# Moving the diagonal-block loads of a Chebyshev graph kernel from the scalar queue to the gpsimd queue

A Trainium2 kernel in raw Bass, reviewed for correctness before it was run.

## The reference

~~~python
import numpy as np
import jax
import jax.numpy as jnp
def _softmax(x, axis=-1):
    return jax.nn.softmax(x, axis=axis)
def _gelu(x):
    return jax.nn.gelu(x, approximate=True)
def _silu(x):
    return jax.nn.silu(x)
def _sigmoid(x):
    return jax.nn.sigmoid(x)
def _layernorm(x, axis=-1, eps=1e-05):
    m = jnp.mean(x, axis=axis, keepdims=True)
    v = jnp.var(x, axis=axis, keepdims=True)
    return (x - m) / jnp.sqrt(v + eps)
def _scatter_add(tgt, idx, src, axis=0):
    return tgt.at[idx].add(src)
def _segment_sum(src, seg, n):
    return jax.ops.segment_sum(src, seg, n)
kernel_name = 'mk_adj_resnorm_d2_adj_r2_2051e1'
def setup_inputs(seed: int=0):
    np.random.seed(seed)
    _w = jnp.asarray
    def _rec_inputs():
        import jax
        import jax.numpy as jnp
        _gk = jax.random.key(seed)
        x = -0.000929 + 1 * jax.random.normal(jax.random.fold_in(_gk, 1), (8192, 64), jnp.float32)
        _a = jax.random.bernoulli(jax.random.fold_in(_gk, 2), 0.000976562, (8192, 8192))
        _a = jnp.logical_or(_a, jnp.swapaxes(_a, -1, -2))
        _a = jnp.logical_or(_a, jnp.eye(8192, dtype=bool))
        _af = _a.astype(jnp.float32)
        _af = _af * jax.random.uniform(jax.random.fold_in(_gk, 3), (8192, 8192), jnp.float32, 0.05, 0.0423436)
        adj = _af
        return (x, adj)
    x, adj = _rec_inputs()
    def _L0_gnn_setup():
        import jax, jax.numpy as jnp
        import numpy as np
        N, F_IN, F_OUT, K = (8192, 64, 64, 3)
        key = jax.random.key(seed)
        k1, k2, k3, k4 = jax.random.split(key, 4)
        x = jax.random.normal(k1, (N, F_IN), dtype=jnp.float32)
        L_tilde = jax.random.normal(k2, (N, N), dtype=jnp.float32) / np.float32(np.sqrt(N))
        stdv = 1.0 / np.sqrt(F_OUT)
        weights = jax.random.uniform(k3, (K + 1, F_IN, F_OUT), dtype=jnp.float32, minval=-stdv, maxval=stdv)
        bias = jax.random.uniform(k4, (F_OUT,), dtype=jnp.float32, minval=-stdv, maxval=stdv)
        return {'x': x, 'L_tilde': L_tilde, 'weights': weights, 'bias': bias}
    _L0_gnn_all = _L0_gnn_setup()
    _L0_gnn_in = {k: v for k, v in _L0_gnn_all.items() if k in ('weights', 'bias')}
    del _L0_gnn_all
    def _L1_gnn_setup():
        import jax, jax.numpy as jnp
        import numpy as np
        N = 5000
        DIM = 64
        F_CONST = 1.0
        B_CONST = 0.1
        R_CONST = 0.01
        key = jax.random.key(seed)
        k1, k2 = jax.random.split(key)
        t = jnp.zeros((1,), dtype=jnp.float32)
        x = jax.random.uniform(k1, (N, DIM), dtype=jnp.float32)
        A = jax.random.uniform(k2, (N, N), dtype=jnp.float32)
        return {'t': t, 'x': x, 'A': A}
    _L1_gnn_all = _L1_gnn_setup()
    _L1_gnn_in = {k: v for k, v in _L1_gnn_all.items() if k in ('t',)}
    del _L1_gnn_all
    return {'x': x, 'adj': adj, 'L0_gnn_weights': _L0_gnn_in['weights'], 'L0_gnn_bias': _L0_gnn_in['bias'], 'L1_gnn_t': _L1_gnn_in['t']}
def reference(x, adj, L0_gnn_weights, L0_gnn_bias, L1_gnn_t):
    import jax
    import jax.numpy as jnp
    def _L0_gnn_ref(x, L_tilde, weights, bias):
        import jax, jax.numpy as jnp
        import numpy as np
        N, F_IN, F_OUT, K = (8192, 64, 64, 3)
        T_prev = x
        out = T_prev @ weights[0]
        T_curr = L_tilde @ x
        out = out + T_curr @ weights[1]
        for k in range(2, K + 1):
            T_next = 2.0 * (L_tilde @ T_curr) - T_prev
            out = out + T_next @ weights[k]
            T_prev, T_curr = (T_curr, T_next)
        return out + bias
    def _L1_gnn_ref(t, x, A):
        import jax, jax.numpy as jnp
        import numpy as np
        N = 5000
        DIM = 64
        F_CONST = 1.0
        B_CONST = 0.1
        R_CONST = 0.01
        Ax = A @ x
        outer = R_CONST * jnp.sum(x * Ax, axis=1, keepdims=True)
        return F_CONST - B_CONST * x - outer
    x = _layernorm(x + _L0_gnn_ref(x, adj, L0_gnn_weights, L0_gnn_bias), axis=-1)
    x = _layernorm(x + _L1_gnn_ref(L1_gnn_t, x, adj), axis=-1)
    return x
_drawn_inputs = setup_inputs
def setup_inputs(seed=0):
    import zlib
    import numpy as np
    out = dict(_drawn_inputs(seed))
    spreads = {}
    factors = {}
    for name, (base, spread) in spreads.items():
        noise = np.random.default_rng([zlib.crc32(name.encode()), seed]).standard_normal(out[name].shape)
        drawn = base * np.exp(spread * noise) if base else spread * noise
        out[name] = jnp.asarray(drawn.astype(out[name].dtype))
    for name, factor in factors.items():
        out[name] = (out[name] * factor).astype(out[name].dtype)
    return out
~~~

## The kernel before

This version passed the check below.

~~~python
from contextlib import ExitStack
import concourse.bass as bass
from concourse import mybir
P = 128
ALU = mybir.AluOpType
F32 = mybir.dt.float32
F32R = mybir.dt.float32r
ACT = mybir.ActivationFunctionType
AX_X = mybir.AxisListType.X
SLOTS = 4
CUT = (0, 6, 9, 9)
TURN, STEPS = 2, (1, 0, 3, 3)
SHORT = 4
SPREAD = 3
OWED_STEPS = STEPS[3]
EPS = 1e-5
F_CONST, B_CONST, R_CONST = 1.0, 0.1, 0.01
DOWN, UP2, DOWN3, LAST = range(4)
NOW = (0, 1, 0, 1)
DIAGONAL = (DOWN, DOWN3)
SPLIT_HALVES = (2, 2, 2, 1)
ORDER = ((0, 1, 2, 3),) * 3 + ((2, 3, 0, 1),)
class Row:
    def __init__(self, sweep, r, n, before, store=None):
        self.sweep, self.r, self.n, self.before = sweep, r, n, before
        self.store = store
        self.postpone, self.owed = False, None
        self.diagonal = sweep in DIAGONAL
        latest = n if isinstance(n, int) else CUT[sweep]
        if sweep != LAST:
            latest = max(0, latest - 1)
        steps = STEPS[before[0]] if before else 0
        turn = 1 if sweep != LAST and latest < SHORT else TURN
        self.turn_at = min(turn, latest)
        self.work_at = tuple(min(turn + 1 + k, latest) for k in range(steps))
        self.close_at = min(turn + 1 + steps, latest)
        self.use_at = min(self.close_at + 1, latest) if sweep != LAST else self.close_at
        self.keep_at = self.use_at if before and sweep != LAST and self.close_at != self.use_at else None
        urgent = sweep != LAST and self.close_at == latest and isinstance(n, int) and n > 0
        self.round_first = urgent or (sweep == LAST and isinstance(n, int) and n < CUT[LAST])
        self.diagonal_at = latest if urgent and sweep == DOWN3 else None
        self.split_first = urgent and sweep == UP2
def rows(eng, nb):
    yield Row(DOWN, 0, nb - 1, None)
    with eng.Fori(1, nb) as r:
        yield Row(DOWN, r, nb - 1, (DOWN, r - 1))
    before = (DOWN, nb - 1)
    for n in range(CUT[UP2]):
        yield Row(UP2, nb - 1 - n, n, before)
        before = (UP2, nb - 1 - n)
    with eng.Fori(CUT[UP2], nb) as n:
        yield Row(UP2, (nb - 1) - n, n, (UP2, nb - n))
    before = (UP2, 0)
    for n in range(CUT[DOWN3]):
        yield Row(DOWN3, n, n, before)
        before = (DOWN3, n)
    with eng.Fori(CUT[DOWN3], nb - 1) as n:
        yield Row(DOWN3, n, n, (DOWN3, n - 1))
    yield Row(DOWN3, nb - 1, nb - 1, (DOWN3, nb - 2))
    before, store, owed = (DOWN3, nb - 1), None, None
    for index, r in enumerate(last_head(nb) + [SPREAD]):
        row = Row(LAST, r, (nb - 1) - r, before, store)
        row.owed = owed
        if row.n < SPREAD:
            row.postpone, row.work_at, row.close_at = True, (), None
        owed = (before, store, 3 * nb + index) if row.postpone else None
        yield row
        store = before[1] if before[0] == LAST else None
        before = (LAST, r)
    yield Row(LAST, SPREAD + 1, (nb - 2) - SPREAD, (LAST, SPREAD), store)
    with eng.Fori(SPREAD + 2, nb - CUT[LAST]) as r:
        yield Row(LAST, r, (nb - 1) - r, (LAST, r - 1), r - 2)
    for n in range(CUT[LAST] - 1, SPREAD - 1, -1):
        yield Row(LAST, nb - 1 - n, n, (LAST, nb - 2 - n), nb - 3 - n)
def last_head(nb):
    return [r for k in range(SPREAD) for r in (k, nb - 1 - k)]
def blocks(eng, row):
    first = max(2, row.use_at + 1)
    if isinstance(row.n, int) and row.n <= first:
        yield from range(max(row.n, row.use_at + 1))
        return
    yield from range(first)
    with eng.Fori(first, row.n) as k:
        yield k
def at(k, position):
    return isinstance(k, int) and isinstance(position, int) and k == position
def column(row, k, nb):
    if row.sweep == DOWN:
        return (row.r + 1 + k) % nb
    if row.sweep == UP2:
        return (nb - 1) - k
    if row.sweep == DOWN3:
        return k
    return row.r + 1 + k
class Count:
    def __init__(self, eng, name, top, start=0):
        self.eng, self.top = eng, top
        self.reg = eng.alloc_register(name)
        eng.reg_mov(self.reg, start)
    def value(self):
        return self.eng.snap(self.reg, min_val=0, max_val=self.top)
    def add(self, by=1):
        self.eng.reg_add(self.reg, self.reg, by)
def chebyshev_program(nc: bass.Bass, a_blocks, x_rows, x_cols, weights, bias, out):
    nb, _, _, _, wide = a_blocks.shape
    tiles = wide // P
    half = tiles // 2
    feat = x_cols.shape[0]
    off_diagonal = nb * (nb - 1)
    assert feat == 64 and wide == 512 and (off_diagonal // 2) % SLOTS == 0
    before_last = off_diagonal * 2 + 2 * nb
    many = 4 * nb * nb * tiles
    last_row = nb - 1 - SPREAD
    with ExitStack() as ctx:
        def sb(name, shape, dtype=F32):
            return ctx.enter_context(nc.sbuf_tensor(name, shape, dtype))
        def psum(name, shape):
            return ctx.enter_context(nc.psum_tensor(name, shape, F32))
        def sem(name):
            return ctx.enter_context(nc.semaphore(name))
        a_ring = sb("a_ring", [P, SLOTS, tiles * wide])
        a_diag = sb("a_diag", [P, 2, tiles * wide])
        a_high = sb("a_high", [P, 2, tiles * wide], F32R)
        a_low = sb("a_low", [P, 2, tiles * wide], F32R)
        operand = sb("operand", [P, nb, tiles, 2, 2, feat], F32R)
        staged = sb("staged", [P, tiles, 2, 2 * feat], F32R)
        staged_again = sb("staged_again", [P, tiles, 2, feat])
        staged_last = sb("staged_last", [P, half, 2, feat])
        cols = sb("cols", [P, nb, wide])
        natural = sb("natural", [P, nb, tiles, feat])
        turn_in = sb("turn_in", [P, wide])
        zero = sb("zero", [P, P])
        bias_all = sb("bias_all", [P, feat])
        turn_w = sb("turn_w", [P, 4, P])
        h = sb("h", [P, tiles, feat])
        sq = sb("sq", [P, tiles, feat])
        stat = sb("stat", [P, 2, tiles])
        eps = sb("eps", [P, 1])
        acc = psum("acc", [P, 2, wide])
        turned = psum("turned", [P, tiles, P])
        s_x = [sem(f"s_x{c}") for c in range(4)]
        s_const = sem("s_const")
        s_ident = sem("s_ident")
        s_opinit = sem("s_opinit")
        s_slot = [sem(f"s_slot{i}") for i in range(SLOTS)]
        s_landed = sem("s_landed")
        s_diag = sem("s_diag")
        s_high = sem("s_high")
        s_low = sem("s_low")
        s_high_d = sem("s_high_d")
        s_low_d = sem("s_low_d")
        s_staged_a = sem("s_staged_a")
        s_staged_p = sem("s_staged_p")
        s_tile = sem("s_tile")
        s_again_in = sem("s_again_in")
        s_again = sem("s_again")
        s_zeroed = sem("s_zeroed")
        s_turnin = sem("s_turnin")
        s_turned = sem("s_turned")
        s_result = sem("s_result")
        s_bank = sem("s_bank")
        s_var = sem("s_var")
        s_std = sem("s_std")
        s_out = sem("s_out")
        def staging(sweep, col, t):
            if sweep == LAST:
                return (staged[:, t, 0].rearrange("p (a f) -> p a f", a=2),
                        operand[:, col, t, :, NOW[LAST], :])
            return (staged[:, t].rearrange("p a f -> p (a f)"),
                    operand[:, col, t].rearrange("p a s f -> p (a s f)"))
        block = ctx.enter_context(nc.Block())
        @block.sync
        def _(sp):
            quads = Count(sp, "quads", many)
            former = Count(sp, "former", many)
            former_last = Count(sp, "former_last", many)
            row_at, col_at, edge = (sp.alloc_register(name) for name in ("row_at", "col_at", "edge"))
            sp.reg_mov(row_at, 0)
            sp.reg_mov(col_at, 1)
            def step(sweep):
                if sweep == DOWN:
                    sp.reg_add(col_at, col_at, 1)
                    sp.reg_alu(col_at, col_at, nb, op=ALU.mod)
                    sp.reg_alu(edge, col_at, row_at, op=ALU.is_equal)
                    sp.reg_add(row_at, row_at, edge)
                    sp.reg_add(col_at, col_at, edge)
                    sp.reg_add(col_at, col_at, edge)
                    sp.reg_alu(col_at, col_at, nb, op=ALU.mod)
                elif sweep == UP2:
                    sp.reg_alu(col_at, col_at, 1, op=ALU.subtract)
                    sp.reg_alu(edge, col_at, row_at, op=ALU.is_equal)
                    sp.reg_alu(row_at, row_at, edge, op=ALU.subtract)
                    sp.reg_alu(row_at, row_at, 0, op=ALU.max)
                    sp.reg_alu(edge, edge, nb, op=ALU.mult)
                    sp.reg_alu(col_at, col_at, edge, op=ALU.max)
                    sp.reg_alu(col_at, col_at, nb - 1, op=ALU.min)
                elif sweep == DOWN3:
                    sp.reg_add(col_at, col_at, 1)
                    sp.reg_alu(edge, col_at, row_at, op=ALU.is_equal)
                    sp.reg_add(row_at, row_at, edge)
                    sp.reg_alu(edge, edge, -nb, op=ALU.mult)
                    sp.reg_add(col_at, col_at, edge)
                    sp.reg_alu(col_at, col_at, 0, op=ALU.max)
                else:
                    sp.reg_add(col_at, col_at, 1)
                    sp.reg_alu(edge, col_at, nb, op=ALU.is_equal)
                    sp.reg_add(row_at, row_at, edge)
                    sp.reg_alu(col_at, col_at, nb, op=ALU.mod)
                    sp.reg_alu(edge, edge, row_at, op=ALU.mult)
                    sp.reg_add(col_at, col_at, edge)
                    sp.reg_alu(edge, edge, 1, op=ALU.min)
                    sp.reg_add(col_at, col_at, edge)
            def quad(sweep, first=False, by_tensor=False, places=None):
                q, f = quads.value(), (former_last if by_tensor else former).value()
                for s in range(SLOTS):
                    if not first or s == SLOTS - 1:
                        oldest = (s + 1) % SLOTS
                        sp.wait_ge(s_slot[oldest], 16 * (q if oldest else q + 1))
                        sp.sem_inc(s_landed, 1)
                    if by_tensor:
                        sp.wait_ge(s_tile, f * (SLOTS * tiles) + ((before_last + s) * tiles + half + 1))
                    elif not first:
                        sp.wait_ge(s_low, f * (SLOTS * 2) + (s + 1) * 2)
                    if places:
                        r, c = places[s]
                    else:
                        r = sp.snap(row_at, min_val=0, max_val=nb - 1)
                        c = sp.snap(col_at, min_val=0, max_val=nb - 1)
                    sp.dma_start(a_ring[:, s, :],
                                 a_blocks[r, c].rearrange("p t i -> p (t i)")).then_inc(s_slot[s], 16)
                    if not places:
                        step(sweep)
                quads.add()
                if by_tensor:
                    former_last.add()
                elif not first:
                    former.add()
            quad(DOWN, first=True)
            with sp.Fori(1, off_diagonal // SLOTS) as _q:
                quad(DOWN)
            triangle = off_diagonal // 2 // SLOTS
            for sweep, start in ((UP2, (nb - 2, nb - 1)), (DOWN3, (1, 0))):
                sp.reg_mov(row_at, start[0])
                sp.reg_mov(col_at, start[1])
                with sp.Fori(0, triangle) as _q:
                    quad(sweep)
            places = [(r, c) for r in last_head(nb) for c in range(r + 1, nb)]
            rest = -len(places) % SLOTS
            places += [(SPREAD, SPREAD + 1 + k) for k in range(rest)]
            for q in range(0, len(places), SLOTS):
                quad(LAST, by_tensor=q > 0, places=places[q:q + SLOTS])
            sp.reg_mov(row_at, SPREAD)
            sp.reg_mov(col_at, SPREAD + 1 + rest)
            with sp.Fori(len(places) // SLOTS, triangle) as _q:
                quad(LAST, by_tensor=True)
            for s in range(1, SLOTS):
                sp.wait_ge(s_slot[s], 16 * (off_diagonal // SLOTS + 3 * triangle))
                sp.sem_inc(s_landed, 1)
            sp.wait_ge(s_out, 16 * nb)
        @block.scalar
        def _(act):
            def load_diagonal(r, place):
                act.dma_start(a_diag[:, place, :], a_blocks[r, r].rearrange("p t i -> p (t i)")
                              ).then_inc(s_diag, 16)
            for c in range(4):
                part = slice(c * nb // 4, (c + 1) * nb // 4)
                act.dma_start(natural[:, part], x_rows[:, part]).then_inc(s_x[c], 16)
            act.dma_start(cols[feat:P], x_cols.rearrange("f (b i) -> f b i", i=wide)).then_inc(s_const, 16)
            load_diagonal(0, 0)
            act.dma_start(bias_all[:, :], bias.rearrange("(a f) -> a f", a=1).broadcast_to([P, feat])
                          ).then_inc(s_const, 16)
            act.wait_ge(s_ident, 5)
            act.dma_start(turn_w[0:feat, 0, 0:feat], weights[1]).then_inc(s_const, 16)
            act.dma_start(turn_w[feat:P, 0, 0:feat], weights[0]).then_inc(s_const, 16)
            act.dma_start(turn_w[0:feat, 2, 0:feat], weights[3]).then_inc(s_const, 16)
            act.dma_start(turn_w[feat:P, 2, 0:feat], weights[2]).then_inc(s_const, 16)
            total = Count(act, "total", many)
            ring = Count(act, "ring", many)
            slot_no = Count(act, "slot_no", SLOTS - 1)
            loads = Count(act, "loads", many)
            agains = Count(act, "agains", many)
            closed = Count(act, "closed", many)
            norms = Count(act, "norms", many)
            freed = Count(act, "freed", many)
            tile_freed = Count(act, "tile_freed", many)
            col_at = act.alloc_register("col_at")
            handled = [0]
            owed = []
            def round_block(sweep, source, ready, done):
                high = a_high[:, total.value() % 2, :]
                for g in range(SPLIT_HALVES[sweep]):
                    if handled[0] >= 2:
                        act.wait_ge(s_tile, freed.value() + (ORDER[sweep].index((g + 1) * half - 1) + 1))
                    if g == 0:
                        act.wait_ge(*ready())
                    part = slice(g * half * wide, (g + 1) * half * wide)
                    act.activation(high[:, part], source[:, part], ACT.Copy).then_inc(done, 1)
                if handled[0] >= 2:
                    freed.add(tiles)
            def stage(sweep):
                col = act.snap(col_at, min_val=0, max_val=nb - 1)
                for t in range(half):
                    if handled[0] >= 1:
                        act.wait_ge(s_tile, tile_freed.value() + (ORDER[sweep].index(t) + 1))
                    place, source = staging(sweep, col, t)
                    act.activation(place, source, ACT.Copy).then_inc(s_staged_a, 1)
                if handled[0] >= 1:
                    tile_freed.add(tiles)
                total.add()
                handled[0] += 1
            def deviation():
                norms.add()
                act.wait_ge(s_var, norms.value())
                act.activation(stat[:, 1, :], stat[:, 1, :], ACT.Sqrt, scale=1.0 / feat, bias=eps[:, 0:1]
                               ).then_inc(s_std, 1)
            def store(r, count):
                act.wait_ge(s_result, count)
                act.dma_start(out[r], natural[:, r]).then_inc(s_out, 16)
            def handle_diagonal(row):
                place = loads.value() % 2
                loads.add()
                count = loads.value()
                round_block(row.sweep, a_diag[:, place, :], lambda: (s_diag, count * 16), s_high_d)
                act.reg_mov(col_at, row.r)
                stage(row.sweep)
            def wait_for_result():
                act.wait_ge(s_result, closed.value())
            for row in rows(act, nb):
                for k in blocks(act, row):
                    needs_deviation = at(k, row.close_at) and row.before and row.before[0] in (DOWN3, LAST)
                    if needs_deviation and not (row.round_first and not at(k, row.n)):
                        deviation()
                    if row.owed and at(k, OWED_STEPS):
                        deviation()
                        if row.owed[1] is not None:
                            store(row.owed[1], closed.value())
                        closed.add()
                    use = at(k, row.use_at) and row.before and not row.postpone
                    if use and row.store is not None:
                        store(row.store, closed.value())
                    if use:
                        closed.add()
                    if at(k, row.n):
                        if use and row.before[0] != LAST:
                            wait_for_result()
                        break
                    if at(k, row.diagonal_at):
                        handle_diagonal(row)
                    if handled[0] == 0:
                        act.wait_ge(s_opinit, 1)
                    slot = slot_no.value()
                    round_block(row.sweep, a_ring[:, slot, :], lambda: (s_landed, ring.value() + 1), s_high)
                    if owed:
                        agains.add()
                        act.wait_ge(s_again, agains.value())
                        load_diagonal(owed.pop(), loads.value() % 2)
                    if needs_deviation and row.round_first:
                        deviation()
                    if use and row.before[0] != LAST:
                        wait_for_result()
                    act.reg_mov(col_at, column(row, k, nb))
                    stage(row.sweep)
                    ring.add()
                    slot_no.add()
                    act.reg_alu(slot_no.reg, slot_no.reg, SLOTS, op=ALU.mod)
                if row.diagonal:
                    if row.diagonal_at is None:
                        handle_diagonal(row)
                    if row.diagonal_at is not None:
                        owed[:] = [row.r + 1]
                    elif not (row.sweep == DOWN3 and at(row.r, nb - 1)):
                        act.reg_mov(col_at, (row.r + 1) % nb)
                        if row.before and row.before[0] in DIAGONAL:
                            agains.add()
                            act.wait_ge(s_again, agains.value())
                        elif row.before:
                            agains.add()
                            act.wait_ge(s_again, nb)
                        load_diagonal(act.snap(col_at, min_val=0, max_val=nb - 1), loads.value() % 2)
            deviation()
            store(last_row - 1, 4 * nb - 1)
            store(last_row, 4 * nb)
        @block.gpsimd
        def _(pool):
            nc.gpsimd.memset(zero[:], 0.0)
            nc.gpsimd.memset(eps[:], EPS)
            nc.gpsimd.memset(staged_again[:], 0.0)
            nc.gpsimd.memset(staged_last[:], 0.0)
            nc.gpsimd.memset(turn_w[:], 0.0).then_inc(s_ident, 1)
            pool.wait_ge(s_ident, 1)
            for kind, sides in ((DOWN, (0,)), (UP2, (1,)), (LAST, (0, 1))):
                for side in sides:
                    rows_of_side = slice(side * feat, (side + 1) * feat)
                    nc.gpsimd.affine_select(out=turn_w[rows_of_side, kind, feat:P],
                                            in_=turn_w[rows_of_side, kind, feat:P],
                                            compare_op=ALU.not_equal, fill=1.0, base=0,
                                            pattern=[[-1, feat]], channel_multiplier=1).then_inc(s_ident, 1)
            closed = Count(pool, "closed", many)
            tile_freed = Count(pool, "tile_freed", many)
            col_at = pool.alloc_register("col_at")
            handled = [0]
            pool.wait_ge(s_ident, 5)
            pool.wait_ge(s_opinit, 1)
            def wait_for_result():
                pool.wait_ge(s_result, closed.value())
            def stage(sweep):
                col = pool.snap(col_at, min_val=0, max_val=nb - 1)
                for t in range(half, tiles):
                    if handled[0] >= 1:
                        pool.wait_ge(s_tile, tile_freed.value() + (ORDER[sweep].index(t) + 1))
                    if sweep == LAST:
                        place, source = staged_last[:, t - half, 1, :], natural[:, col, t, :]
                    else:
                        place, source = staging(sweep, col, t)
                    nc.gpsimd.tensor_copy(place, source).then_inc(s_staged_p, 1)
                if handled[0] >= 1:
                    tile_freed.add(tiles)
                handled[0] += 1
            for row in rows(pool, nb):
                for k in blocks(pool, row):
                    if at(k, row.use_at) and row.before:
                        closed.add()
                    if at(k, row.n):
                        break
                    if at(k, row.diagonal_at):
                        pool.reg_mov(col_at, row.r)
                        stage(row.sweep)
                    pool.reg_mov(col_at, column(row, k, nb))
                    if at(k, row.use_at) and row.before and row.before[0] != LAST:
                        wait_for_result()
                    stage(row.sweep)
                if row.diagonal and row.diagonal_at is None:
                    pool.reg_mov(col_at, row.r)
                    if at(row.n, 0) and row.before:
                        wait_for_result()
                    stage(row.sweep)
        @block.tensor
        def _(pe):
            total = Count(pe, "total", many)
            slot_no = Count(pe, "slot_no", SLOTS - 1)
            blocks_landed = Count(pe, "blocks_landed", many, start=off_diagonal * 2)
            ring = Count(pe, "ring", many)
            diag = Count(pe, "diag", many)
            agains = Count(pe, "agains", many)
            row_no = Count(pe, "row_no", many)
            banks = Count(pe, "banks", many, start=1)
            def multiply(sweep, bank, start, on_diagonal=False):
                x = total.value()
                high, low = a_high[:, x % 2, :], a_low[:, x % 2, :]
                count, split = (diag, s_low_d) if on_diagonal else (ring, s_low)
                y = count.value()
                if sweep == LAST:
                    pe.wait_ge(s_landed, blocks_landed.value() + 1)
                    blocks_landed.add()
                for t in ORDER[sweep]:
                    g = t // half
                    if t % half == 0 and g < SPLIT_HALVES[sweep]:
                        pe.wait_ge(split, y + (g + 1))
                    pe.wait_ge(s_staged_a if t < half else s_staged_p, x * half + (t % half + 1))
                    part = slice(t * wide, (t + 1) * wide)
                    if g < SPLIT_HALVES[sweep]:
                        passes = [(staged[:, t, 0, :], high[:, part]), (staged[:, t, 0, :], low[:, part]),
                                  (staged[:, t, 1, :], high[:, part])]
                        if sweep == LAST:
                            passes.pop()
                    else:
                        passes = [(staged_last[:, t - half].rearrange("p s f -> p (s f)"),
                                   a_ring[:, slot_no.value(), part])]
                    for n, (stationary, moving) in enumerate(passes):
                        last = nc.tensor.matmul(acc[:, bank, :], stationary, moving,
                                                start=start and t == ORDER[sweep][0] and n == 0, stop=False,
                                                skip_group_check=True)
                    last.then_inc(s_tile, 1)
                total.add()
                count.add(SPLIT_HALVES[sweep])
                if not on_diagonal:
                    slot_no.add()
                    pe.reg_alu(slot_no.reg, slot_no.reg, SLOTS, op=ALU.mod)
            def multiply_again(bank):
                place = agains.value() % 2
                agains.add()
                pe.wait_ge(s_again_in, agains.value())
                for t in range(tiles):
                    last = nc.tensor.matmul(acc[:, bank, :], staged_again[:, t].rearrange("p s f -> p (s f)"),
                                            a_diag[:, place, t * wide:(t + 1) * wide],
                                            start=False, stop=False, skip_group_check=True)
                last.then_inc(s_again, 1)
            def turn(sweep, number):
                pe.wait_ge(s_turnin, number)
                part = {DOWN: slice(0, P), DOWN3: slice(0, feat)}.get(sweep, slice(feat, P))
                for t in range(tiles):
                    last = nc.tensor.matmul(turned[:, t, part], turn_in[:, t * P:(t + 1) * P],
                                            turn_w[:, sweep, part], start=True, stop=True)
                last.then_inc(s_turned, 1)
            for row in rows(pe, nb):
                number = row_no.value()
                bank, bank_before = number % 2, (number + 1) % 2
                if row.before:
                    if not (row.before[0] == LAST and not at(row.before[1], 0)):
                        pe.wait_ge(s_bank, banks.value())
                    banks.add()
                for k in blocks(pe, row):
                    if at(k, row.turn_at) and row.before:
                        turn(row.before[0], number)
                    if at(k, row.diagonal_at):
                        multiply(row.sweep, bank, at(k, 0), on_diagonal=True)
                    if at(k, row.close_at) and row.before and row.before[0] in DIAGONAL:
                        multiply_again(bank_before)
                    if at(k, row.n):
                        break
                    multiply(row.sweep, bank, at(k, 0) and row.diagonal_at != 0)
                if row.diagonal and row.diagonal_at is None:
                    multiply(row.sweep, bank, at(row.n, 0), on_diagonal=True)
                elif at(row.n, 0):
                    for t in range(tiles):
                        last = nc.tensor.matmul(acc[:, bank, t * P:(t + 1) * P], zero[:], zero[:], start=True,
                                                stop=False, skip_group_check=True)
                    last.then_inc(s_zeroed, 1)
                row_no.add()
            turn(LAST, 4 * nb)
        @block.vector
        def _(dve):
            nc.vector.memset(operand[:, :, :, :, 1, :].bitcast(F32), 0.0)
            for c in range(4):
                part = slice(c * nb // 4, (c + 1) * nb // 4)
                dve.wait_ge(s_x[c], 16)
                nc.vector.tensor_copy(operand[:, part, :, 0, 0, :], natural[:, part])
                dve.drain()
                last = nc.vector.tensor_tensor(operand[:, part, :, 1, 0, :], natural[:, part],
                                               operand[:, part, :, 0, 0, :], ALU.subtract)
            last.then_inc(s_opinit, 1)
            dve.sem_inc(s_bank, 1)
            total = Count(dve, "total", many)
            ring = Count(dve, "ring", many)
            slot_no = Count(dve, "slot_no", SLOTS - 1)
            diag = Count(dve, "diag", many)
            loads = Count(dve, "loads", many)
            agains = Count(dve, "agains", many)
            row_no = Count(dve, "row_no", many)
            norms = Count(dve, "norms", many)
            halves = (slice(0, feat), slice(feat, P))
            def split_block(sweep, source, count, ready, done):
                x, y = total.value(), count.value()
                for g in range(SPLIT_HALVES[sweep]):
                    part = slice(g * half * wide, (g + 1) * half * wide)
                    dve.wait_ge(ready, y + (g + 1))
                    nc.vector.tensor_tensor(a_low[:, x % 2, part], source[:, part],
                                            a_high[:, x % 2, part], ALU.subtract).then_inc(done, 1)
                total.add()
                count.add(SPLIT_HALVES[sweep])
            def take_mean():
                nc.vector.tensor_reduce(out=stat[:, 0, :], in_=h[:], op=ALU.add, axis=AX_X)
                dve.drain()
            def center():
                nc.vector.scalar_tensor_tensor(out=h[:],
                                               in0=stat[:, 0, :].unsqueeze(2).broadcast_to([P, tiles, feat]),
                                               scalar=-1.0 / feat, in1=h[:], op0=ALU.mult, op1=ALU.add)
                dve.drain()
            def square():
                nc.vector.tensor_tensor(sq[:], h[:], h[:], ALU.mult)
                dve.drain()
                nc.vector.tensor_reduce(out=stat[:, 1, :], in_=sq[:], op=ALU.add, axis=AX_X
                                        ).then_inc(s_var, 1)
                norms.add()
            def normalise(r):
                dve.wait_ge(s_std, norms.value())
                nc.vector.reciprocal(stat[:, 0, :], stat[:, 1, :])
                dve.drain()
                return nc.vector.tensor_tensor(natural[:, r], h[:],
                                               stat[:, 0, :].unsqueeze(2).broadcast_to([P, tiles, feat]),
                                               ALU.mult)
            def gather_result(sweep, r, bank, sums, count):
                now = NOW[sweep]
                mine, other = halves[now], halves[1 - now]
                if sweep in DIAGONAL:
                    nc.vector.tensor_copy(turn_in[other], cols[other, r])
                dve.wait_ge(sums, count)
                if sweep == DOWN:
                    nc.vector.tensor_copy(turn_in[mine], acc[mine, bank]).then_inc(s_turnin, 1)
                elif sweep == LAST:
                    nc.vector.tensor_copy(turn_in[other], acc[other, bank])
                    nc.vector.tensor_tensor(turn_in[mine], acc[mine, bank], cols[mine, r], ALU.add
                                            ).then_inc(s_turnin, 1)
                else:
                    nc.vector.scalar_tensor_tensor(out=turn_in[mine], in0=acc[mine, bank], scalar=2.0,
                                                   in1=cols[mine, r], op0=ALU.mult, op1=ALU.add
                                                   ).then_inc(s_turnin, 1)
            def clear_operand(r):
                nc.vector.tensor_copy(operand[:, r, :, :, 1, :],
                                      zero[:, 0:feat].unsqueeze(1).unsqueeze(1).broadcast_to([P, tiles, 2, feat]))
            def store_operand(r, side, value):
                nc.vector.tensor_copy(operand[:, r, :, 0, side, :], value)
                dve.drain()
                return nc.vector.tensor_tensor(operand[:, r, :, 1, side, :], value,
                                               operand[:, r, :, 0, side, :], ALU.subtract)
            def work_on(step, sweep, r, number):
                by_rows, share = turned[:, :, feat:P], turned[:, :, 0:feat]
                if step == 0 and sweep in (DOWN3, LAST):
                    dve.wait_ge(s_turned, number)
                if sweep == DOWN3:
                    if step == 0:
                        nc.vector.tensor_tensor(h[:], natural[:, r], share, ALU.add)
                        dve.drain()
                        take_mean()
                    elif step == 1:
                        center()
                    else:
                        square()
                elif sweep == LAST:
                    outer = stat[:, 0, :]
                    if step == 0:
                        nc.vector.tensor_tensor(sq[:], natural[:, r], by_rows, ALU.mult)
                        nc.vector.tensor_scalar(h[:], natural[:, r], 1.0 - B_CONST, F_CONST, ALU.mult, ALU.add)
                        dve.drain()
                        nc.vector.tensor_reduce(out=outer, in_=sq[:], op=ALU.add, axis=AX_X)
                        dve.drain()
                    elif step == 1:
                        nc.vector.scalar_tensor_tensor(
                            out=h[:], in0=outer.unsqueeze(2).broadcast_to([P, tiles, feat]),
                            scalar=-R_CONST, in1=h[:], op0=ALU.mult, op1=ALU.add)
                        dve.drain()
                    else:
                        take_mean()
                        center()
                        square()
            def store_result(sweep, r, number):
                side = 1 - NOW[sweep]
                by_rows, share = turned[:, :, feat:P], turned[:, :, 0:feat]
                if sweep in (DOWN, UP2):
                    dve.wait_ge(s_turned, number)
                    if sweep == DOWN:
                        nc.vector.tensor_copy(staged_again[:, :, 1, :], by_rows).then_inc(s_again_in, 1)
                    store_operand(r, side, by_rows).then_inc(s_result, 1)
                    if sweep == DOWN:
                        nc.vector.tensor_tensor(natural[:, r], natural[:, r], share, ALU.add)
                elif sweep == DOWN3:
                    normalise(r)
                    dve.drain()
                    nc.vector.tensor_copy(staged_again[:, :, 1, :], natural[:, r]).then_inc(s_again_in, 1)
                    store_operand(r, side, natural[:, r]).then_inc(s_result, 1)
                else:
                    normalise(r).then_inc(s_result, 1)
            def keep_sums(sweep, r, bank):
                now = NOW[sweep]
                mine, other = halves[now], halves[1 - now]
                if sweep in (DOWN, UP2):
                    nc.vector.scalar_tensor_tensor(out=cols[other, r], in0=acc[other, bank], scalar=2.0,
                                                   in1=cols[other, r], op0=ALU.mult, op1=ALU.subtract)
                    nc.vector.tensor_copy(cols[mine, r], turn_in[mine]).then_inc(s_bank, 1)
                elif sweep == DOWN3:
                    nc.vector.tensor_copy(cols[other, r], acc[other, bank]).then_inc(s_bank, 1)
                else:
                    dve.sem_inc(s_bank, 1)
            for row in rows(dve, nb):
                number = row_no.value()
                bank_before = (number + 1) % 2
                blocks_before = total.value()
                def split_ring_block():
                    split_block(row.sweep, a_ring[:, slot_no.value(), :], ring, s_high, s_low)
                    slot_no.add()
                    dve.reg_alu(slot_no.reg, slot_no.reg, SLOTS, op=ALU.mod)
                def keep_row_before():
                    if row.before[0] in DIAGONAL:
                        agains.add()
                        dve.wait_ge(s_again, agains.value())
                    keep_sums(*row.before, bank_before)
                def split_diagonal():
                    split_block(row.sweep, a_diag[:, loads.value() % 2, :], diag, s_high_d, s_low_d)
                    loads.add()
                for k in blocks(dve, row):
                    if at(k, 0) and row.sweep == DOWN3 and not (at(row.r, 0) or at(row.r, nb - 1)):
                        clear_operand(row.r + 1)
                    if not row.before and isinstance(k, int) and 0 < k <= 4:
                        if k == 1:
                            dve.wait_ge(s_const, 6 * 16)
                        part = slice((k - 1) * nb // 4, k * nb // 4)
                        nc.vector.tensor_tensor(
                            natural[:, part], natural[:, part],
                            bias_all[:].unsqueeze(1).unsqueeze(1).broadcast_to([P, nb // 4, tiles, feat]), ALU.add)
                    if at(k, 0) and at(row.diagonal_at, 0):
                        split_diagonal()
                    if at(k, row.turn_at) and row.before:
                        sweep, before = row.before
                        dve.drain()
                        no_block = sweep in (UP2, LAST) and at(before, nb - 1)
                        sums, count = (s_zeroed, 1 if sweep == UP2 else 2) if no_block else (s_tile, blocks_before * tiles)
                        gather_result(sweep, before, bank_before, sums, count)
                        if row.sweep == DOWN3 and at(row.r, 0):
                            clear_operand(0)
                            clear_operand(1)
                        if at(k, row.diagonal_at) and k > 0:
                            split_diagonal()
                    elif at(k, row.diagonal_at):
                        split_diagonal()
                    if at(k, row.close_at) and row.split_first:
                        split_ring_block()
                    if row.owed and isinstance(k, int) and k < OWED_STEPS:
                        work_on(k, *row.owed[0], row.owed[2])
                    if row.owed and at(k, OWED_STEPS):
                        store_result(*row.owed[0], row.owed[2])
                        dve.drain()
                    for step, position in enumerate(row.work_at):
                        if at(k, position):
                            work_on(step, *row.before, number)
                    if at(k, row.close_at) and row.before:
                        store_result(*row.before, number)
                    if at(k, row.n):
                        break
                    if not (at(k, row.close_at) and row.split_first):
                        split_ring_block()
                    if at(k, row.keep_at):
                        keep_row_before()
                if row.diagonal and row.diagonal_at is None:
                    split_diagonal()
                if row.before and row.keep_at is None:
                    keep_row_before()
                row_no.add()
            dve.drain()
            gather_result(LAST, last_row, (4 * nb + 1) % 2, s_tile, total.value() * tiles)
            for step in range(3):
                work_on(step, LAST, last_row, 4 * nb)
            store_result(LAST, last_row, 4 * nb)
def kernel(x, adj, L0_gnn_weights, L0_gnn_bias, L1_gnn_t):
    import numpy as np
    import concourse.bacc as bacc
    from concourse.bass_utils import run_bass_kernel_spmd
    n, feat = x.shape
    wide = 512
    nb, tiles = n // wide, wide // P
    adj, x = np.asarray(adj), np.asarray(x)
    a_blocks = np.ascontiguousarray(
        adj.reshape(nb, wide, nb, tiles, P).transpose(0, 2, 4, 3, 1))
    x_rows = np.ascontiguousarray(x.reshape(nb, tiles, P, feat).transpose(2, 0, 1, 3))
    arrays = {"a_blocks": a_blocks, "x_rows": x_rows, "x_cols": np.ascontiguousarray(x.T),
              "weights": np.ascontiguousarray(L0_gnn_weights), "bias": np.ascontiguousarray(L0_gnn_bias)}
    nc = bacc.Bacc("TRN2", target_bir_lowering=False, num_devices=1)
    args = [nc.dram_tensor(k, v.shape, F32, kind="ExternalInput").ap() for k, v in arrays.items()]
    out = nc.dram_tensor("out", (nb, P, tiles, feat), F32, kind="ExternalOutput").ap()
    chebyshev_program(nc, *args, out)
    result = run_bass_kernel_spmd(nc, [arrays], core_ids=[0])
    got = result.results[0]["out"]
    return np.ascontiguousarray(got.transpose(0, 2, 1, 3).reshape(n, feat))
~~~

## The change

The diagonal blocks of the adjacency matrix are prefetched into the two places of `a_diag`, one row ahead. The change issues these DMAs from gpsimd instead of the scalar engine, so the scalar engine no longer waits on `s_again` or spends issue time between rounding and staging. Gpsimd keeps its own `loads` and `agains` counts and issues the load for row r+1 after it has staged row r. The deferred-load list `owed` on the scalar engine is then no longer needed.

~~~diff
--- before.py
+++ after.py
@@ -258,16 +258,12 @@
                 sp.sem_inc(s_landed, 1)
             sp.wait_ge(s_out, 16 * nb)
         @block.scalar
         def _(act):
-            def load_diagonal(r, place):
-                act.dma_start(a_diag[:, place, :], a_blocks[r, r].rearrange("p t i -> p (t i)")
-                              ).then_inc(s_diag, 16)
             for c in range(4):
                 part = slice(c * nb // 4, (c + 1) * nb // 4)
                 act.dma_start(natural[:, part], x_rows[:, part]).then_inc(s_x[c], 16)
             act.dma_start(cols[feat:P], x_cols.rearrange("f (b i) -> f b i", i=wide)).then_inc(s_const, 16)
-            load_diagonal(0, 0)
             act.dma_start(bias_all[:, :], bias.rearrange("(a f) -> a f", a=1).broadcast_to([P, feat])
                           ).then_inc(s_const, 16)
             act.wait_ge(s_ident, 5)
             act.dma_start(turn_w[0:feat, 0, 0:feat], weights[1]).then_inc(s_const, 16)
@@ -277,16 +273,14 @@
             total = Count(act, "total", many)
             ring = Count(act, "ring", many)
             slot_no = Count(act, "slot_no", SLOTS - 1)
             loads = Count(act, "loads", many)
-            agains = Count(act, "agains", many)
             closed = Count(act, "closed", many)
             norms = Count(act, "norms", many)
             freed = Count(act, "freed", many)
             tile_freed = Count(act, "tile_freed", many)
             col_at = act.alloc_register("col_at")
             handled = [0]
-            owed = []
             def round_block(sweep, source, ready, done):
                 high = a_high[:, total.value() % 2, :]
                 for g in range(SPLIT_HALVES[sweep]):
                     if handled[0] >= 2:
@@ -349,12 +343,8 @@
                     if handled[0] == 0:
                         act.wait_ge(s_opinit, 1)
                     slot = slot_no.value()
                     round_block(row.sweep, a_ring[:, slot, :], lambda: (s_landed, ring.value() + 1), s_high)
-                    if owed:
-                        agains.add()
-                        act.wait_ge(s_again, agains.value())
-                        load_diagonal(owed.pop(), loads.value() % 2)
                     if needs_deviation and row.round_first:
                         deviation()
                     if use and row.before[0] != LAST:
                         wait_for_result()
@@ -362,27 +352,18 @@
                     stage(row.sweep)
                     ring.add()
                     slot_no.add()
                     act.reg_alu(slot_no.reg, slot_no.reg, SLOTS, op=ALU.mod)
-                if row.diagonal:
-                    if row.diagonal_at is None:
-                        handle_diagonal(row)
-                    if row.diagonal_at is not None:
-                        owed[:] = [row.r + 1]
-                    elif not (row.sweep == DOWN3 and at(row.r, nb - 1)):
-                        act.reg_mov(col_at, (row.r + 1) % nb)
-                        if row.before and row.before[0] in DIAGONAL:
-                            agains.add()
-                            act.wait_ge(s_again, agains.value())
-                        elif row.before:
-                            agains.add()
-                            act.wait_ge(s_again, nb)
-                        load_diagonal(act.snap(col_at, min_val=0, max_val=nb - 1), loads.value() % 2)
+                if row.diagonal and row.diagonal_at is None:
+                    handle_diagonal(row)
             deviation()
             store(last_row - 1, 4 * nb - 1)
             store(last_row, 4 * nb)
         @block.gpsimd
         def _(pool):
+            def load_diagonal(r, place):
+                pool.dma_start(a_diag[:, place, :], a_blocks[r, r].rearrange("p t i -> p (t i)")
+                               ).then_inc(s_diag, 16)
             nc.gpsimd.memset(zero[:], 0.0)
             nc.gpsimd.memset(eps[:], EPS)
             nc.gpsimd.memset(staged_again[:], 0.0)
             nc.gpsimd.memset(staged_last[:], 0.0)
@@ -396,11 +377,14 @@
                                             compare_op=ALU.not_equal, fill=1.0, base=0,
                                             pattern=[[-1, feat]], channel_multiplier=1).then_inc(s_ident, 1)
             closed = Count(pool, "closed", many)
             tile_freed = Count(pool, "tile_freed", many)
+            loads = Count(pool, "loads", many)
+            agains = Count(pool, "agains", many)
             col_at = pool.alloc_register("col_at")
             handled = [0]
             pool.wait_ge(s_ident, 5)
+            load_diagonal(0, 0)
             pool.wait_ge(s_opinit, 1)
             def wait_for_result():
                 pool.wait_ge(s_result, closed.value())
             def stage(sweep):
@@ -433,8 +417,20 @@
                     pool.reg_mov(col_at, row.r)
                     if at(row.n, 0) and row.before:
                         wait_for_result()
                     stage(row.sweep)
+                if row.diagonal:
+                    loads.add()
+                    if not (row.sweep == DOWN3 and at(row.r, nb - 1)):
+                        pool.reg_mov(col_at, (row.r + 1) % nb)
+                        if row.before and row.before[0] in DIAGONAL:
+                            agains.add()
+                            pool.wait_ge(s_again, agains.value())
+                        elif row.before:
+                            agains.add()
+                            pool.wait_ge(s_again, nb)
+                        c = pool.snap(col_at, min_val=0, max_val=nb - 1)
+                        load_diagonal(c, loads.value() % 2)
         @block.tensor
         def _(pe):
             total = Count(pe, "total", many)
             slot_no = Count(pe, "slot_no", SLOTS - 1)
~~~

## The check

The check is the build for the chip, then a run in the instruction-level simulator with its race detector on. The run must end, and the outputs must be finite and agree with the reference within bounds. The ways it can end:

A. it passes
B. a data race: two accesses to the same memory (SBUF, PSUM or DRAM) that nothing orders, a PSUM bank conflict among them
C. a semaphore race: a wait that different increments can meet, or an increment or clear that is not ordered with a wait and can change what the wait sees
D. deadlock or hang: instructions wait on each other for ever, whether the build finds the cycle, the simulator stops, or the run times out
E. NaN or inf turns up in an output or on the way
F. wrong values: finite, but they differ from the reference by more than the check allows
G. a read of memory that was never written or still holds another tile's data, or an access out of bounds
H. the build refuses the kernel: no space, an operand or instruction that the hardware rules do not allow, or a check of the builder such as low-precision accumulation
I. the chip stops the program with an error

## The review, before the run

**Reuse of `a_diag`: safe.** At the end of row r gpsimd has `loads` = r+1 and writes place (r+1)%2, which held diagonal r-1.
- Gpsimd first runs `pool.wait_ge(s_again, agains.value())` with value r. That increment comes from `multiply_again` in row r, the last reader of diagonal r-1.
- The earlier readers lie behind it. PE waited for `s_low_d` (vector done), and vector waited for `s_high_d` (scalar done).

**Counts over the sweeps, nb = 16: safe.**
- DOWN rows 1..15 wait for 1..15. The UP2 head row makes the 16th increment, and DOWN3 row 0 waits for `nb` = 16.
- DOWN3 row r then waits for 16+r, which PE supplies in that same row.
- Row 15 of DOWN loads block 0 into place 0, and the last DOWN3 row loads nothing. The scalar `loads` count still agrees.

**Deadlock: none found.** Gpsimd waits for `s_again` only after staging every block of the row. PE reaches `multiply_again` at `close_at`, before it needs any staging of the next row. In DOWN3 rows 1..7 the diagonal is staged before the last ring block, so dropping `owed` closes no cycle.

**Build: plausible.** Both sides are F32, so nothing is cast. The other gpsimd code already uses `reg_mov` and `snap` on the same expressions. The SBUF tensors add up to about 210,700 bytes per partition, under the 208 KiB left beside the descriptor scratch. No operand shape changed.

**`s_diag`: the least trustworthy place.** All diagonal loads increment one semaphore by 16. Scalar waits for intermediate totals through `lambda: (s_diag, count * 16)`.

Before the change, scalar was both waiter and issuer. `handle_diagonal(row)` waited for 16(r+1) before the same engine issued load r+1. The deferred loads also came after that wait. So one load at most was outstanding on `s_diag`.

Now gpsimd issues and never waits for `s_diag`. Take row 0:
- Load 0 goes out after `pool.wait_ge(s_ident, 5)`. Gpsimd then stages 15 ring blocks and the diagonal, block 15.
- The last staging wait asks for all four tiles of block 14 in `s_tile`. PE needs scalar's rounding and staging of block 14 for that, but not scalar's rounding of the diagonal.
- `row.before` is None, so there is no `s_again` wait. `load_diagonal(1, 1)` follows at once.

Nothing orders load 1 after load 0 has landed, or after scalar's wait for 16. Later rows are alike. `s_again` ≥ r is met at `close_at` of row r, before diagonal r is handled, so load r+1 can be outstanding beside load r. Only DOWN3 rows 1..7 escape, because staging their last ring block waits for the diagonal's tiles.

A DMA's 16 counts come from engines that finish independently. The Trainium skill's page "DMA: Bandwidth & Descriptors" says two DMAs in flight on one semaphore can meet a wait before the first has landed, and that sharing a queue does not order them. Eight counts from load 0 and eight from load 1 satisfy `s_diag` ≥ 16.

In ordinary timing load r has about 15 blocks of work to land, so the values would probably be right. A detector that works from ordering would still object. The rest of the kernel respects this rule: four `s_x` semaphores, and one `s_slot` per slot with SP turning landings into `s_landed`. `s_const` and `s_out` are shared, but each is waited for only at its full total.

A repair is one `s_diag` semaphore per place, or a gpsimd wait for `s_diag` ≥ 16·`loads` before each further load.

**Numerics:** the arithmetic is unchanged, and no new uninitialised read appears.

Chances: A 22%, B 6%, C 62%, D 3%, E 0.5%, F 1%, G 1.5%, H 3%, I 1%.

Forecast: C

## The result

The version failed with a semaphore race.

~~~text
SemaphoreRace: Pool (I-15271) increments semaphore 112:s_diag from 16 to 32 and is not ordered after Activation (I-45053)'s wait for it >= 16, which can be met by Pool (I-15039) (incremented it to 16) and also by this update: on hardware the wait may pass after either.
~~~

## The repair

A later version passed the same check. Against the failing version:

~~~diff
--- before.py
+++ after.py
@@ -379,6 +379,7 @@
             closed = Count(pool, "closed", many)
             tile_freed = Count(pool, "tile_freed", many)
             loads = Count(pool, "loads", many)
+            rounded = Count(pool, "rounded", many)
             agains = Count(pool, "agains", many)
             col_at = pool.alloc_register("col_at")
             handled = [0]
@@ -420,16 +421,15 @@
                     stage(row.sweep)
                 if row.diagonal:
                     loads.add()
+                    rounded.add(2)
                     if not (row.sweep == DOWN3 and at(row.r, nb - 1)):
                         pool.reg_mov(col_at, (row.r + 1) % nb)
-                        if row.before and row.before[0] in DIAGONAL:
+                        if row.before:
                             agains.add()
-                            pool.wait_ge(s_again, agains.value())
-                        elif row.before:
-                            agains.add()
-                            pool.wait_ge(s_again, nb)
-                        c = pool.snap(col_at, min_val=0, max_val=nb - 1)
-                        load_diagonal(c, loads.value() % 2)
+                        pool.wait_ge(s_high_d, rounded.value())
+                        if row.before:
+                            pool.wait_ge(s_again, agains.value() if row.before[0] in DIAGONAL else nb)
+                        load_diagonal(pool.snap(col_at, min_val=0, max_val=nb - 1), loads.value() % 2)
         @block.tensor
         def _(pe):
             total = Count(pe, "total", many)
~~~

## Which parts matter

Each of these was run through the same check:

- only the part of the repair at lines 382 to 382 (from `agains = Count(pool, "agains", many)`) of the failing version: failed with a semaphore race, as before

## Why

**The fault.** The change separated the engine that issues diagonal loads from the engine that waits for them. Every load raises the same semaphore, through `).then_inc(s_diag, 16)`. The scalar engine waits for running totals of it through `lambda: (s_diag, count * 16)`. Except in DOWN3 rows 1 to 7, nothing on gpsimd holds back load r+1 until the scalar engine's wait for load r has passed.

The message fits row 0 of DOWN. A step from 16 to 32 is the second load, and a wait for 16 is the one with `count` equal to 1, so it belongs to the first `handle_diagonal`.

With nb = 16 the order of events is as follows.
- Gpsimd issues `load_diagonal(0, 0)` after `pool.wait_ge(s_ident, 5)`.
- It stages ring blocks 0 to 14, then the diagonal as block 15. For that last staging `tile_freed` is 14 × 4 = 56, so the final wait is `s_tile` ≥ 60, which means that block 14 has been multiplied.
- Block 14 needs the scalar engine's rounding and staging of block 14. It does not need the scalar engine to have begun the diagonal, where the wait on `s_diag` stands.
- `row.before` is None, so neither `s_again` branch is taken, and gpsimd issues `load_diagonal(c, loads.value() % 2)` at once.

So the second load's increments are not ordered after the wait for 16, and part of them can fill that count while the first load is unfinished. The tool states the missing order and that the wait may pass after either load's update; that part of a load can fill the count follows from how a DMA's 16 counts arrive.

By the code the later DOWN rows are alike: `s_again` ≥ r comes from `multiply_again` in row r, before diagonal r is handled. The tool names only the first case, and no run shows whether it would report the others.

**The repair.** The lines that cure it are `rounded.add(2)` and `pool.wait_ge(s_high_d, rounded.value())`. The scalar engine raises `s_high_d` once per rounded half, and `SPLIT_HALVES` is 2 for both DOWN and DOWN3. After diagonal number m the target is therefore 2m, for example 34 at row 0 of DOWN3, the 17th diagonal.

Reaching 2m proves that the wait for 16m passed and that both halves were read. Only then does the next load go out, so at most one load is outstanding on `s_diag`. That restores the order which the earlier version had because the scalar engine both waited and issued. It is a cure and not a silencing.

The declaration `rounded = Count(pool, "rounded", many)` serves only these two lines. Run alone it failed with the same race, as expected, since nothing then uses the count.

The rest of the hunk is rearrangement. Both old branches called `agains.add()`, the `s_again` targets are the same, and the `snap` has only moved inside the call. The two curing lines were not run without that rearrangement.

## On a chip

It could do harm on a chip, though perhaps rarely: the Trainium skill's page "DMA: Bandwidth & Descriptors" says that two DMAs in flight on one semaphore can let a wait pass before the earlier one has fully landed, and reports stale data from this on trn2. Here the scalar engine would round a partly landed diagonal block and give wrong values without an error. By the code, load 0 has about fifteen blocks of work in which to land before load 1 is issued, and no run shown here measures how often that would fail.

## The review in hindsight

The review forecast C and named the semaphore, the two loads and the wait that the tool then reported. The deciding step was to ask what the last staging wait of row 0 proves: "PE needs scalar's rounding and staging of block 14 for that, but not scalar's rounding of the diagonal." Together with the missing `s_again` wait in row 0, this left load 1 unordered.

One of its two proposed repairs gives a weaker order than the repair that passed, although it would keep the second load's counts from meeting the wait before the first load has landed. "a gpsimd wait for `s_diag` ≥ 16·`loads` before each further load" would order load 1 after load 0 has landed, but not after the scalar engine's wait. The tool's complaint is about order after that wait, so it is not settled whether the checker would accept this form; it was not run. The repair that passed waits for `s_high_d`, which does prove that the scalar engine's wait is over.

## What to carry to other kernels

When a DMA moves to another engine's queue, list the orders that program order gave for free while one engine both waited and issued, and replace each with a wait. For a semaphore shared by successive DMAs and waited for at intermediate totals, check what orders each further DMA's increments against the consumer's previous wait; issuing that DMA only after the wait has passed is enough. A wait that protects the buffer need not protect the count: with two places, `s_again` here answers for the load before the latest one. Here `s_high_d` protects the count because its target covers the consumer's work on the latest load issued; check the target of any such signal in the same way.
